# A change to a kernel

A Trainium2 kernel in raw Bass. Each change is traced through the code before it is run; then its result is given, and at the end why.

## The inputs

From the reference program:

~~~python
kernel_name = 'mk_adj_preln_d4_adj_r2_29eb0b'
~~~

The reference program's inputs, by name, type and shape:

~~~text
x: float32 [16, 512, 128]
adj: float32 [512, 512]
L0_gnn_Wg0: float32 [128, 128]
L0_gnn_bg0: float32 [128]
L0_gnn_Wg1: float32 [128, 128]
L0_gnn_bg1: float32 [128]
L0_gnn_Wih: float32 [4, 512, 128]
L0_gnn_Whh: float32 [4, 512, 128]
L0_gnn_bih: float32 [4, 512]
L0_gnn_bhh: float32 [4, 512]
L1_gnn_W: float32 [128, 128]
L1_gnn_a: float32 [256, 1]
L2_gnn_W1: float32 [256, 128]
L2_gnn_b1: float32 [256]
L2_gnn_g1: float32 [256]
L2_gnn_be1: float32 [256]
L2_gnn_W2: float32 [128, 256]
L2_gnn_b2: float32 [128]
L2_gnn_g2: float32 [128]
L2_gnn_be2: float32 [128]
L3_gnn_Wqkv: float32 [128, 384]
L3_gnn_Wo: float32 [128, 128]
~~~

## The kernel

This version passes the check below. Parts that the changes do not touch are left out, as marked.

~~~python
from contextlib import ExitStack
import concourse.bass as bass
from concourse import mybir
F32 = mybir.dt.float32
F32R = mybir.dt.float32r
ALU = mybir.AluOpType
ACT = mybir.ActivationFunctionType
P = 128
NB, T, D = 16, 512, 128
CH = T // P
SKIP = 4
HALVES = 2
EPS = 1e-5
NEG = -1e30
SLOPE = 0.2
VECS = [("bih", 16), ("bg0", 1), ("b1", 2), ("g1", 2), ("be1", 2), ("b2", 1), ("g2", 1), ("be2", 1), ("a", 2)]
COL, _at = {}, 0
for _name, _n in VECS:
    COL[_name] = _at
    _at += _n
NVEC = _at
BHH_COL = 32
class Step:
    def __init__(self, j, slot):
        self.j, self.slot = j, slot
    def has(self, lag):
        return not isinstance(self.j, int) or 0 <= self.j - lag < NB
    def b(self, lag):
        return self.j - lag
    def ring(self, lag, n):
        return (self.slot - lag) % n
    def from_(self, lag, n):
        return not isinstance(self.j, int) or self.j - lag >= n
def pipeline(eng, start, unroll, lags, step):
    for j in range(start):
        step(Step(j, j))
    with eng.Fori(0, (NB - start) // unroll) as i:
        for k in range(unroll):
            step(Step(i * unroll + (start + k), start + k))
    for j in range(NB, NB + lags):
        step(Step(j, j))
def program(nc, x, adj, Wg0, bg0, Wg1, bg1, Wih, Whh, bih, bhh, gat_W, gat_a,
            W1, b1, g1, be1, W2, b2, g2, be2, Wqkv, Wo, out):
    ctx = ExitStack()
    with ctx:
        def sb(name, shape, dt=F32):
            return ctx.enter_context(nc.sbuf_tensor(name, shape, dt))
        def sem(name):
            return ctx.enter_context(nc.semaphore(name))
        bank = [ctx.enter_context(nc.psum_tensor(f"bank{i}", [P, 512], F32)) for i in range(8)]
        X = sb("x_stream", [P, NB, CH, D])
        A = sb("adj_rows", [P, CH, T])
# ... lines 53 to 60 left out
        V = sb("vec_cols", [P, 48])
# ... lines 62 to 101 left out
        SR = sb("scratch_r", [P, 8192], F32R)
        SF = sb("scratch_f", [P, 9728])
        def carve(t, at, *dims):
            n = 1
            for d in dims:
                n *= d
            v = t[:, at:at + n]
            names = "abcd"[:len(dims)]
            if len(dims) > 1:
                v = v.rearrange(f"p ({' '.join(names)}) -> p {' '.join(names)}",
                                **{c: d for c, d in zip(names, dims)})
            return v
# ... lines 114 to 123 left out
        N = carve(SF, 0, 4, CH, D)
# ... lines 125 to 139 left out
        TG = carve(SF, 0, 2, 4, T)
        CC = carve(SF, 4096, 2, T)
        TC = carve(SF, 5120, 2, T)
        HF = carve(SF, 6144, 2, T)
        TA = carve(SF, 7168, T)
        TB = carve(SF, 7680, T)
        HT = carve(SF, 2048, T)
        AG = carve(SF, 2560, T)
        U = carve(SF, 3072, 2, CH, T)
        PT = carve(SF, 7168, CH, T)
        NT = carve(SF, 9216, T)
        OS = carve(SF, 9216, T)
# ... lines 152 to 154 left out
        RZ = carve(SF, 2048, 2, HALVES, T)
# ... lines 156 to 173 left out
        def apart(dve):
            pads.append(len(pads) % 32)
            dve.memset(pad[0:1, pads[-1]:pads[-1] + 1], 0.0)
        def ln_stats(dve, st, lag, nth):
            b, r = st.b(lag), st.ring(lag, 2)
            n = nth * NB + b
            if nth or st.from_(lag, 2):
                dve.wait_ge(ln_sums, n - 1)
            apart(dve)
            for c in range(CH):
                i = dve.bn_stats(stats[:, r, c, :], X[:, bass.ds(b, 1), c, :].rearrange("p o d -> p (o d)"))
            i.then_inc(ln_stats_done, 1)
        def ln_scale(pool, st, lag, nth):
            b, r = st.b(lag), st.ring(lag, 2)
            n = nth * NB + b
            me, vc_e, mo, vc_o = (stats[:, r, :, i] for i in (1, 2, 4, 5))
            pool.wait_ge(ln_stats_done, n + 1)
            pool.tensor_tensor(ln_d[:, :], me, mo, ALU.subtract)
            pool.tensor_tensor(ln_s[:, :], me, mo, ALU.add)
            pool.tensor_tensor(ln_q[:, :], vc_e, vc_o, ALU.add).then_inc(ln_sums, 1)
            pool.wait_ge(ln_sums, n + 1)
            pool.tensor_tensor(ln_dd[:, :], ln_d[:, :], ln_d[:, :], ALU.mult)
            pool.tensor_tensor(ln_m[:, :], ln_s[:, :], neg_half[:, :], ALU.mult)
            pool.tensor_tensor(ln_qe[:, :], ln_q[:, :], d_eps[:, :], ALU.add).then_inc(ln_square, 1)
            pool.wait_ge(ln_square, n + 1)
            pool.tensor_tensor(ln_dq[:, :], ln_dd[:, :], quarter_d[:, :], ALU.mult).then_inc(ln_quarter, 1)
            pool.wait_ge(ln_quarter, n + 1)
            pool.tensor_tensor(ln_v[:, :], ln_dq[:, :], ln_qe[:, :], ALU.add).then_inc(ln_dvar, 1)
            pool.wait_ge(ln_dvar, n + 1)
            pool.tensor_tensor(ln_p[:, :], ln_v[:, :], neg_half[:, :], ALU.pow).then_inc(ln_root, 1)
            pool.wait_ge(ln_root, n + 1)
            if nth or st.from_(lag, 2):
                pool.wait_ge(ln_normed, n - 1)
            pool.tensor_tensor(rstd[:, r, :], ln_p[:, :], sqrt_d[:, :], ALU.mult).then_inc(ln_rstd, 1)
            pool.wait_ge(ln_rstd, n + 1)
            pool.tensor_tensor(nbias[:, r, :], ln_m[:, :], rstd[:, r, :], ALU.mult).then_inc(ln_scale_ready, 1)
        def ln_apply(act, st, lag, nth, ring):
            b, r = st.b(lag), st.ring(lag, 2)
            n = nth * NB + b
            act.wait_ge(ln_scale_ready, n + 1)
            for c in range(CH):
                i = act.activation(N[:, st.ring(lag, ring), c, :],
                                   X[:, bass.ds(b, 1), c, :].rearrange("p o d -> p (o d)"),
                                   ACT.Relu, bias=nbias[:, r, c:c + 1], scale=rstd[:, r, c:c + 1])
            i.then_inc(ln_normed, 1)
        def product(pe, o, w, xv, first=True, last=True):
            pe.matmul(o, w[0], xv[0], start=first, stop=False)
            pe.matmul(o, w[0], xv[1], start=False, stop=False)
            return pe.matmul(o, w[1], xv[0], start=False, stop=last)
        def colb(t, b):
            return t[:, bass.ds(b, 1), :].rearrange("p o t -> p (o t)")
        gcn_h = sem("gcn_h_split")
        gcn_agg, gcn_agg_hi, gcn_agg_split = sem("gcn_agg"), sem("gcn_agg_hi"), sem("gcn_agg_split")
        gcn_z, gcn_z_sum, gcn_z_hi, gcn_z_split = sem("gcn_z"), sem("gcn_z_sum"), sem("gcn_z_hi"), sem("gcn_z_split")
        gcn_y, gcn_y_sum, gcn_y_hi, gcn_y_split = sem("gcn_y"), sem("gcn_y_sum"), sem("gcn_y_hi"), sem("gcn_y_split")
        gcn_o, gcn_o_hi, gcn_o_split = sem("gcn_o"), sem("gcn_o_hi"), sem("gcn_o_split")
        gcn_hh = sem("gcn_h_hi")
        ahat_tmp = sem("ahat_tmp")
        gate_mm = sem("gate_mm")
        cell_gates = sem("cell_gates")
        all_gates = sem("all_gates")
        cell_parts = sem("cell_parts")
        cell_new = sem("cell_new")
        cell_tanh = sem("cell_tanh")
        h_full, h_hi, h_split = sem("h_full"), sem("h_hi"), sem("h_split")
        def attention_events(name, events):
            return {k: sem(f"{name}_{k}") for k in events.split()}
        gat = attention_events("gat", "col t1 x_new t2 nt proj s1 s1_8 u e_top l_top bias relu v exp pt_mm pt_dve pt_act ag_mm ag "
                        "out_mm rden final")
        att = attention_events("att", "bn_in col t1 x_new t2 nt_hi nt w_hi w_split proj qt_hi qt sc u bias exp pt_mm pt_dve pt_act ag_mm ag out_mm rden final")
        l2_hi, l2_split = sem("l2_h_hi"), sem("l2_h_split")
        l2_agg, l2_agg_hi, l2_agg_split = sem("l2_agg"), sem("l2_agg_hi"), sem("l2_agg_split")
        l2_z, l2_zstats = sem("l2_z"), sem("l2_z_stats")
        bn_chain, bn_var, bn_rs, bn_ready = sem("bn_chain"), sem("bn_var"), sem("bn_rs"), sem("bn_ready")
        l2_z2, l2_relu, l2_r_hi, l2_r_split = sem("l2_z2"), sem("l2_relu"), sem("l2_r_hi"), sem("l2_r_split")
        l2_o, l2_o_hi, l2_o_stats, l2_o_split = sem("l2_o"), sem("l2_o_hi"), sem("l2_o_stats"), sem("l2_o_split")
        causal_ready, mask_ready = sem("causal_ready"), sem("mask_ready")
        out_dma = sem("out_dma")
        block = ctx.enter_context(nc.Block())
        GATES = (0, 2, 1, 3)
        def lstm_units(p):
            nb = {1: 1, 2: 2, 3: 2, 4: 4}[p]
            return nb, T // p, NB // (2 * nb)
        SUB, GAT0 = {1: 0}, {1: 0}
        for _p in range(1, SKIP + 1):
            _r = lstm_units(_p)[2]
            SUB[_p + 1] = SUB[_p] + _r * _p * 2
            GAT0[_p + 1] = GAT0[_p] + _r * 2 * (4 * _p - 1)
        def lstm_walk(p, emit):
            R_ = lstm_units(p)[2]
            emit(0)
            return R_
        def col_view(t, p, r, k, s):
            nb, nw, _ = lstm_units(p)
            v = t[:, bass.ds((r * 2 + k) * nb, nb), 0:nw * p]
            return v.rearrange("q b (w s) -> q b w s", s=p)[:, :, :, s]
        def tile_view(v, p):
            nb, nw, _ = lstm_units(p)
            return v[:, 0:nb * nw].rearrange("q (b w) -> q b w", b=nb)
        def lstm_loop(eng, body):
            for p in range(1, SKIP + 1):
                R_ = lstm_units(p)[2]
                body(p, 0)
                if R_ == 2:
                    body(p, 1)
                else:
                    with eng.Fori(1, R_) as r:
                        body(p, r)
        SETUP = ["vec", "adj", "adj", "adj", "adj", "rowsum", "colsum", "diag", "bg1", "tw", "bnw", "fold"]
        G0 = len(SETUP)
        LATE = ["deg", "dinv"] + ["ahat"] * 4 + ["wih"] * 4 + ["whh"] * 3
        @block.sync
        def _(sp):
            sp.dma_start(A[:, :, :], adj.rearrange("(c p) s -> p c s", p=P)).then_inc(in_adj, 16)
            r = 0
            for ap, n in ((bih.rearrange("l (g d) -> (l g) d", d=P), 16), (bg0.rearrange("(o d) -> o d", o=1), 1),
                          (b1.rearrange("(o d) -> o d", o=2), 2), (g1.rearrange("(o d) -> o d", o=2), 2),
                          (be1.rearrange("(o d) -> o d", o=2), 2), (b2.rearrange("(o d) -> o d", o=1), 1),
                          (g2.rearrange("(o d) -> o d", o=1), 1), (be2.rearrange("(o d) -> o d", o=1), 1),
                          (gat_a.rearrange("(k o) u -> k (o u)", k=2), 2)):
                sp.dma_start(vec_rows[r:r + n, :], ap).then_inc(in_vec, 16)
                r += n
            sp.dma_start(bhh_rows[0:16, :], bhh.rearrange("l (g d) -> (l g) d", d=P)).then_inc(in_vec, 16)
            sp.dma_start(bg1_row[:, :], bg1.rearrange("(o d) -> o d", o=1)).then_inc(in_vec, 16)
            sp.dma_start(gcn_w32[:, 0, :], Wg0).then_inc(in_gcn_w, 16)
            sp.dma_start(gcn_w32[:, 1, :], Wg1).then_inc(in_gcn_w, 16)
            xv = x.rearrange("b (c p) d -> p b c d", p=P)
            for q in range(4):
                for b in range(4 * q, 4 * q + 4):
                    sp.dma_start(X[:, b, :, :], xv[:, b, :, :]).then_inc(in_x[q], 16)
                if q == 0:
                    sp.dma_start(gat_w[:, :], gat_W).then_inc(in_small, 16)
                    sp.dma_start(wo32[:, :], Wo).then_inc(in_small, 16)
                    sp.dma_start(stage_w[:, 0, :], gat_W).then_inc(in_small, 16)
                    sp.dma_start(stage_w[:, 4:6, :], W1.rearrange("(h p) d -> p h d", p=P)).then_inc(in_small, 16)
                    sp.dma_start(stage_w[:, 6:8, :], W2.rearrange("o (h d) -> o h d", h=2)).then_inc(in_small, 16)
                    sp.dma_start(stage_w[:, 1:4, :], Wqkv.rearrange("c (k d) -> c k d", k=3)).then_inc(in_small, 16)
            sp.dma_start(wih_rows[:, :, :], Wih.rearrange("l (g p) d -> p (l g) d", p=P)).then_inc(in_lstm, 16)
            sp.dma_start(whh_rows[:, :, :], Whh[1:SKIP].rearrange("l (g p) d -> p (l g) d", p=P)).then_inc(in_lstm, 16)
            sp.wait_ge(gat["final"], NB)
            sp.dma_start(A[:, :, :], adj.rearrange("(c p) s -> p c s", p=P)).then_inc(in_adj2, 16)
            ov = out.rearrange("b (c p) d -> p b c d", p=P)
            with sp.Fori(0, NB) as b:
                sp.wait_ge(att["final"], b + 1)
                sp.dma_start(ov[:, bass.ds(b, 1), :, :], X[:, bass.ds(b, 1), :, :]).then_inc(out_dma, 16)
            sp.wait_ge(out_dma, 16 * NB)
        @block.gpsimd
        def _(pool):
            pool.memset(ones[:, :], 1.0).then_inc(consts, 1)
            pool.memset(neg_half[:, :], -0.5).then_inc(consts, 1)
            pool.memset(d_eps[:, :], D * EPS).then_inc(consts, 1)
            pool.memset(quarter_d[:, :], D / 4).then_inc(consts, 1)
            pool.memset(sqrt_d[:, :], float(D) ** 0.5).then_inc(consts, 1)
            pool.wait_ge(consts, 1)
            pool.affine_select(out=ident[:, :], in_=ones[:, :], compare_op=ALU.is_equal, fill=0.0, base=0,
                               pattern=[[-1, P]], channel_multiplier=1).then_inc(consts, 1)
            pool.wait_ge(consts, 6)
            def gcn_step(st):
                if st.has(0):
                    ln_scale(pool, st, 0, 0)
            pipeline(pool, 2, 2, 0, gcn_step)
            pool.wait_ge(deg_ready, 1)
            pool.tensor_tensor(dinv[:, :], deg[:, :], neg_half[:, :], ALU.pow).then_inc(dinv_ready, 1)
            def gat_step(st):
                if st.has(0):
                    b = st.b(0)
                    if st.from_(0, 1):
                        pool.wait_ge(gat["t1"], b)
                    pool.tensor_tensor(HT, colb(Ch, b).bitcast(F32), colb(Cl, b).bitcast(F32),
                                       ALU.add).then_inc(gat["col"], 1)
                    ln_scale(pool, st, 0, 1)
            pool.wait_ge(h_split, SUB[SKIP + 1])
            pipeline(pool, 2, 2, 0, gat_step)
            pipeline(pool, 2, 2, 0, lambda st: ln_scale(pool, st, 0, 2))
            pool.wait_ge(bn_var, 1)
            pool.tensor_tensor(brs[:, 0:2], bve[:, 0:2], neg_half[:, 0:2], ALU.pow).then_inc(bn_rs, 1)
            pool.wait_ge(in_adj2, 16)
            for c in range(CH):
                blk = A[:, c, c * P:(c + 1) * P]
                pool.affine_select(out=blk, in_=blk, compare_op=ALU.is_ge, fill=NEG, base=0,
                                   pattern=[[-1, P]], channel_multiplier=1).then_inc(causal_ready, 1)
            pool.wait_ge(bn_var, 2)
            pool.tensor_tensor(brs[:, 2:3], bve[:, 2:3], neg_half[:, 0:1], ALU.pow).then_inc(bn_rs, 1)
            def att_step(st):
                if st.has(0):
                    b = st.b(0)
                    if st.from_(0, 1):
                        pool.wait_ge(att["col"], b)
                    pool.tensor_tensor(OS, colb(Ch, b).bitcast(F32), colb(Cl, b).bitcast(F32),
                                       ALU.add).then_inc(att["bn_in"], 1)
                    ln_scale(pool, st, 0, 3)
            pool.wait_ge(l2_o_split, NB)
            pipeline(pool, 2, 2, 0, att_step)
        @block.tensor
        def _(pe):
            pe.wait_ge(consts, 6)
            def transposes4(bk, srcs):
                for i, s in enumerate(srcs):
                    mm = pe.transpose(bank[bk][:, i * P:(i + 1) * P], s, ident[:, :])
                return mm
            for g, kind in enumerate(SETUP):
                bk = bank[g % 8]
                if g >= 8:
                    pe.wait_ge(prep_done, g - 7)
                if kind == "vec":
                    pe.wait_ge(in_vec, 16 * 11)
                    pe.transpose(bk[:, 0:NVEC], vec_rows[0:NVEC, :], ident[0:NVEC, 0:NVEC])
                    mm = pe.transpose(bk[:, BHH_COL:BHH_COL + 16], bhh_rows[0:16, :], ident[0:16, 0:16])
                elif kind == "adj":
                    c = g - 1
                    if c == 0:
                        pe.wait_ge(in_adj, 16)
                    mm = transposes4(g % 8, [A[:, t, c * P:(c + 1) * P] for t in range(CH)])
                elif kind == "rowsum":
                    pe.wait_ge(prep_done, 5)
                    for c in range(CH):
                        pe.matmul(bk[:, :], ones_r[:, :], Ath[:, c, :], start=(c == 0), stop=False)
                        mm = pe.matmul(bk[:, :], ones_r[:, :], Atl[:, c, :], start=False, stop=(c == CH - 1))
                elif kind == "colsum":
                    for c in range(CH):
                        mm = pe.matmul(bk[:, :], ones[:, :], A[:, c, :], start=(c == 0), stop=(c == CH - 1))
                elif kind == "diag":
                    pe.wait_ge(diag_ready, 1)
                    mm = pe.matmul(bk[:, :], ones[:, :], diag_blocks.rearrange("p a b -> p (a b)"),
                                   start=True, stop=True)
                elif kind == "bg1":
                    mm = pe.matmul(bk[:, 0:P], ones[0:1, :], bg1_row[:, :], start=True, stop=True)
                elif kind == "tw":
                    pe.wait_ge(in_small, 16 * 6)
                    mm = transposes4(g % 8, [stage_w[:, i, :] for i in range(4)])
                elif kind == "bnw":
                    mm = transposes4(g % 8, [stage_w[:, i, :] for i in range(4, 8)])
                else:
                    pe.wait_ge(prep_done, g)
                    pe.matmul(bk[:, 0:2], tw[:, 0, :], V[:, COL["a"]:COL["a"] + 2], start=True, stop=True)
                    pe.matmul(bk[:, P:2 * P], tw[:, 1, :], tw[:, 2, :], start=True, stop=True)
                    mm = pe.matmul(bk[:, 2 * P:3 * P], tw[:, 3, :], wo32[:, :], start=True, stop=True)
                mm.then_inc(prep_mm, 1)
            pe.wait_ge(prep_done, G0)
            def gcn_step(st):
                if st.has(2):
                    b, r = st.b(2), st.ring(2, 2)
                    pe.wait_ge(gcn_h, b + 1)
                    if st.from_(2, 2):
                        pe.wait_ge(gcn_agg_split, b - 1)
                    for c in range(CH):
                        mm = product(pe, bank[r][:, :], (Hh[:, r, c, :], Hl[:, r, c, :]), (Ath[:, c, :], Atl[:, c, :]),
                                     c == 0, c == CH - 1)
                    mm.then_inc(gcn_agg, 1)
                if st.has(3):
                    b, r = st.b(3), st.ring(3, 2)
                    pe.wait_ge(gcn_agg_split, b + 1)
                    if st.from_(3, 2):
                        pe.wait_ge(gcn_z_sum, b - 1)
                    product(pe, bank[2 + r][:, :], (gcn_wh[:, 0, :], gcn_wl[:, 0, :]),
                            (Gh[:, r, :], Gl[:, r, :])).then_inc(gcn_z, 1)
                if st.has(4):
                    b, r = st.b(4), st.ring(4, 2)
                    pe.wait_ge(gcn_z_split, b + 1)
                    if st.from_(4, 2):
                        pe.wait_ge(gcn_y_sum, b - 1)
                    for c in range(CH):
                        cs = slice(c * P, (c + 1) * P)
                        mm = product(pe, bank[4 + r][:, cs], (Zh[:, r, cs], Zl[:, r, cs]),
                                     (gcn_wh[:, 1, :], gcn_wl[:, 1, :]))
                    mm.then_inc(gcn_y, 1)
                if st.has(5):
                    b, r = st.b(5), st.ring(5, 2)
                    pe.wait_ge(gcn_y_split, b + 1)
                    if st.from_(5, 1):
                        pe.wait_ge(gcn_o_split, b)
                    for c in range(CH):
                        mm = product(pe, bank[6][:, :], (Yh[:, r, c, :], Yl[:, r, c, :]), (Ath[:, c, :], Atl[:, c, :]),
                                     c == 0, c == CH - 1)
                    mm.then_inc(gcn_o, 1)
            pipeline(pe, 6, 2, 5, gcn_step)
            pe.wait_ge(gcn_o_split, NB)
            pe.wait_ge(in_lstm, 32)
            for i, kind in enumerate(LATE):
                g = G0 + i
                if i >= 8:
                    pe.wait_ge(prep_done, g - 7)
                if kind == "deg":
                    mm = transposes4(i % 8, [deg_rows[:, c * P:(c + 1) * P] for c in range(CH)])
                elif kind == "dinv":
                    pe.wait_ge(dinv_col, 1)
                    mm = transposes4(i % 8, [Th[:, 0, c * P:(c + 1) * P] for c in range(CH)])
                elif kind == "ahat":
                    c = i - 2
                    pe.wait_ge(diag_ready, 2)
                    mm = transposes4(i % 8, [diag_blocks[:, c, :] if t == c else A[:, t, c * P:(c + 1) * P]
                                             for t in range(CH)])
                elif kind == "wih":
                    mm = transposes4(i % 8, [wih_rows[:, 4 * (i - 6) + k, :] for k in range(4)])
                else:
                    mm = transposes4(i % 8, [whh_rows[:, 4 * (i - 10) + k, :] for k in range(4)])
                mm.then_inc(prep_mm, 1)
            pe.wait_ge(prep_done, G0 + len(LATE))
            def lstm_pair(p, r):
                nb, nw, _ = lstm_units(p)
                if p > 1:
                    per = 2 * (p - 1) * nb // lstm_units(p - 1)[0]
                    pe.wait_ge(h_split, SUB[p - 1] + per * (r + 1))
                for s in range(p):
                    for k in range(2):
                        q = SUB[p] + (r * p + s) * 2 + k
                        if not (p == 1 and isinstance(r, int) and r == 0):
                            pe.wait_ge(all_gates, q - 1)
                        gates = [g for g in GATES if s > 0 or g != 1]
                        xs = (col_view(Ch, p, r, k, s), col_view(Cl, p, r, k, s))
                        for g in gates:
                            o = tile_view(bank[4 * k + g], p)
                            gs = slice(g * P, (g + 1) * P)
                            mm = product(pe, o, (WXh[:, p - 1, gs], WXl[:, p - 1, gs]), xs, True, s == 0)
                            if s == 0:
                                mm.then_inc(gate_mm, 1)
                        if s > 0:
                            pe.wait_ge(h_split, q - 1)
                            hs = (tile_view(STh[:, k, :], p), tile_view(STl[:, k, :], p))
                            for g in gates:
                                o = tile_view(bank[4 * k + g], p)
                                gs = slice(g * P, (g + 1) * P)
                                product(pe, o, (WHh[:, p - 2, gs], WHl[:, p - 2, gs]), hs, False,
                                        True).then_inc(gate_mm, 1)
            lstm_loop(pe, lstm_pair)
            def back_to_rows(st, s):
                b = st.b(0)
                pe.wait_ge(s["col"], b + 1)
                if st.from_(0, 1):
                    pe.wait_ge(s["x_new"], b)
                transposes4(0, [HT[:, c * P:(c + 1) * P] for c in range(CH)]).then_inc(s["t1"], 1)
            def rows_to_col(st, s, nth):
                b, r = st.b(1), st.ring(1, 4)
                pe.wait_ge(ln_normed, nth * NB + b + 1)
                if st.from_(1, 1):
                    pe.wait_ge(s["nt"], b)
                transposes4(1, [N[:, r, c, :] for c in range(CH)]).then_inc(s["t2"], 1)
            def attend(st, s):
                b, r = st.b(4), st.ring(4, 4)
                pe.wait_ge(s["pt_act"], 2 * b + 2)
                pe.wait_ge(s["pt_dve"], 2 * b + 2)
                if st.from_(4, 1):
                    pe.wait_ge(s["final"], b)
                for c in range(CH):
                    t0 = 0 if s is gat else c * P
                    mm = pe.matmul(bank[7][:, t0:T], N[:, r, c, :], PT[:, c, t0:T], start=(c == 0), stop=(c == CH - 1))
                mm.then_inc(s["ag_mm"], 1)
            def project_out(st, s, w):
                pe.wait_ge(s["ag"], st.b(4) + 1)
                for c in range(CH):
                    mm = pe.matmul(bank[7][:, c * P:(c + 1) * P], AG[:, c * P:(c + 1) * P], w, start=True, stop=True)
                mm.then_inc(s["out_mm"], 1)
            def probs_t(st, s, c, bk):
                b = st.b(3)
                pe.wait_ge(s["exp"], 4 * b + c + 1)
                if c >= 2:
                    pe.wait_ge(s["pt_act"] if c % 2 == 0 else s["pt_dve"], 2 * b + 1)
                elif st.from_(3, 1):
                    pe.wait_ge(s["pt_act"] if c % 2 == 0 else s["pt_dve"], 2 * b)
                n = CH if s is gat else c + 1
                transposes4(bk + c % 2, [U[:, st.ring(3, 2), c, i * P:(i + 1) * P] for i in range(n)]
                            ).then_inc(s["pt_mm"], 1)
            def gat_step(st):
                if st.has(0):
                    if st.from_(0, 2):
# ... lines 539 to 565 left out
            pe.wait_ge(all_gates, SUB[SKIP + 1])
            pipeline(pe, 8, 4, 4, gat_step)
            def l2_step(st):
                if st.has(2):
# ... lines 570 to 586 left out
            pe.wait_ge(gat["final"], NB)
            pipeline(pe, 6, 2, 3, l2_step)
            def l2b_step(st):
                if st.has(0):
# ... lines 591 to 606 left out
            pe.wait_ge(l2_zstats, NB)
            pipeline(pe, 4, 2, 1, l2b_step)
            def att_step(st):
                def scores(c):
                    b, r = st.b(2), st.ring(2, 2)
                    w = (c + 1) * P
                    if c >= 2 or st.from_(2, 1):
                        pe.wait_ge(att["u"], 4 * b + c - 1)
                    q = slice(c * P, w)
                    product(pe, bank[3 + c % 2][:, 0:w], (QTh[:, r, q], QTl[:, r, q]),
                            (NTh[:, r, 0:w], NTl[:, r, 0:w])).then_inc(att["sc"], 1)
# ... lines 618 to 636 left out
                    product(pe, bank[2][:, :], (w_qkh, w_qkl), (NTh[:, r, :], NTl[:, r, :])).then_inc(att["proj"], 1)
                if st.has(2):
                    scores(2)
                if st.has(3):
                    probs_t(st, att, 1, 5)
                if st.has(2):
                    scores(3)
                if st.has(3):
                    probs_t(st, att, 2, 5)
                    probs_t(st, att, 3, 5)
            pe.wait_ge(att["w_split"], 1)
            pe.wait_ge(l2_o_split, NB)
            pipeline(pe, 8, 4, 4, att_step)
        @block.scalar
        def _(act):
            act.wait_ge(consts, 6)
            act.activation(s1x[:, 0:1], ones[:, 0:1], ACT.Tanh)
            act.activation(ones_r[:, :], ones[:, :], ACT.Copy).then_inc(prep_hi, 1)
            act.wait_ge(in_gcn_w, 32)
            act.activation(gcn_wh[:, :, :], gcn_w32[:, :, :], ACT.Copy).then_inc(prep_hi, 1)
            def copy_hi(g, bk, dst, scale=1.0):
                act.wait_ge(prep_mm, g + 1)
                act.activation(dst, bank[bk][:, :], ACT.Copy, scale=scale).then_inc(prep_hi, 1)
            for g, kind in enumerate(SETUP):
                if kind == "adj":
                    copy_hi(g, g % 8, Ath[:, g - 1, :])
                elif kind == "bnw":
                    copy_hi(g, g % 8, bn_wh[:, :, :].rearrange("p a b -> p (a b)"))
            def gcn_step(st):
                if st.has(1):
                    b = st.b(1)
                    if st.from_(1, 2):
                        act.wait_ge(gcn_h, b - 1)
                    ln_apply(act, st, 1, 0, 2)
                if st.has(2):
                    b, r = st.b(2), st.ring(2, 2)
                    act.wait_ge(gcn_agg, b + 1)
                    if st.from_(2, 2):
                        act.wait_ge(gcn_z, b - 1)
                    act.activation(Gh[:, r, :], bank[r][:, :], ACT.Copy).then_inc(gcn_agg_hi, 1)
                if st.has(3):
                    b, r = st.b(3), st.ring(3, 2)
                    act.wait_ge(gcn_z_sum, b + 1)
                    if st.from_(3, 2):
                        act.wait_ge(gcn_y, b - 1)
                    act.activation(Zh[:, r, :], T1[:, r, :], ACT.Relu).then_inc(gcn_z_hi, 1)
                if st.has(4):
                    b, r = st.b(4), st.ring(4, 2)
                    act.wait_ge(gcn_y_sum, b + 1)
                    if st.from_(4, 2):
                        act.wait_ge(gcn_o, b - 1)
                    act.activation(Yh[:, r, :, :].rearrange("p a b -> p (a b)"), T2[:, r, :],
                                   ACT.Copy).then_inc(gcn_y_hi, 1)
                if st.has(5):
                    b = st.b(5)
                    act.wait_ge(gcn_o, b + 1)
                    act.activation(colb(Ch, b), bank[6][:, :], ACT.Relu).then_inc(gcn_o_hi, 1)
            pipeline(act, 6, 2, 5, gcn_step)
            act.wait_ge(gcn_o_split, NB)
            for i, kind in enumerate(LATE):
                g = G0 + i
                if kind == "ahat":
                    c = i - 2
                    act.wait_ge(ahat_tmp, c + 1)
                    act.activation(Ath[:, c, :], Th[:, (c + 1) % 2, :], ACT.Copy).then_inc(prep_hi, 1)
                elif kind == "wih":
                    copy_hi(g, i % 8, WXh[:, i - 6, :], 1.0 if i == 6 else 0.5)
                elif kind == "whh":
                    copy_hi(g, i % 8, WHh[:, i - 10, :], 0.5)
            def lstm_pair(p, r):
                def gates(s, k):
                    q = SUB[p] + (r * p + s) * 2 + k
                    order = [g for g in GATES if s > 0 or g != 1]
                    base = GAT0[p] + r * 2 * (4 * p - 1) + (k * 3 if s == 0 else 6 + (s - 1) * 8 + k * 4)
                    if not (p == 1 and isinstance(r, int) and r == 0):
                        act.wait_ge(h_full, q - 1)
                    for n, g in enumerate(order):
                        act.wait_ge(gate_mm, base + n + 1)
                        i = act.activation(tile_view(TG[:, k, g, :], p), tile_view(bank[4 * k + g], p), ACT.Tanh,
                                           bias=lstm_bias[:, p - 1, g:g + 1], scale=1.0 if g == 2 else 0.5)
                        if n == len(order) - 2:
                            i.then_inc(cell_gates, 1)
                    i.then_inc(all_gates, 1)
                def tanh_c(s, k):
                    q = SUB[p] + (r * p + s) * 2 + k
                    act.wait_ge(cell_new, q + 1)
                    act.activation(tile_view(TC[:, k, :], p), tile_view(CC[:, k, :], p), ACT.Tanh,
                                   scale=0.5).then_inc(cell_tanh, 1)
                for s in range(p):
                    for k in range(2):
                        gates(s, k)
                        if p > 1:
                            tanh_c(s, k)
                        elif k == 1:
                            tanh_c(0, 0)
                            tanh_c(0, 1)
            lstm_loop(act, lstm_pair)
            def pt_copy(st, c, s, bk):
                b = st.b(3)
                act.wait_ge(s["pt_mm"], 4 * b + c + 1)
                if c == 0 and st.from_(3, 1):
                    act.wait_ge(s["ag_mm"], b)
                n = CH if s is gat else c + 1
                act.activation(PT[:, 0:n, c * P:(c + 1) * P],
                               bank[bk][:, 0:n * P].rearrange("p (a b) -> p a b", b=P), ACT.Copy).then_inc(s["pt_act"], 1)
            def exp_row(st, c, s):
                b, r = st.b(3), st.ring(3, 2)
                w = T if s is gat else (c + 1) * P
                if c == 0:
                    act.wait_ge(s["bias"], b + 1)
                    if s is gat:
                        act.wait_ge(s["v"], 4 * b + 4)
                    if st.from_(3, 2):
                        act.wait_ge(s["rden"], b - 1)
                act.activation(U[:, r, c, 0:w], U[:, r, c, 0:w], ACT.Exp, bias=soft_b[:, r, c:c + 1],
                               accum_out=den[:, r, c:c + 1]).then_inc(s["exp"], 1)
            def attended(st, s):
                b = st.b(4)
                act.wait_ge(s["ag_mm"], b + 1)
                if st.from_(4, 1):
                    act.wait_ge(s["out_mm"], b)
                act.activation(AG, bank[7][:, :], ACT.Copy).then_inc(s["ag"], 1)
            def gat_step(st):
                def relu_part(c):
                    b = st.b(2)
                    if c == 0:
                        act.wait_ge(gat["s1_8"], b + 1)
                    act.wait_ge(gat["u"], 4 * b + c + 1)
                    if c >= 1 or st.from_(2, 1):
                        act.wait_ge(gat["v"], 4 * b + c)
                    act.activation(bank[6][:, :], U[:, st.ring(2, 2), c, :], ACT.Relu, bias=s1x[:, c:c + 1],
                                   scale=1.0 - SLOPE).then_inc(gat["relu"], 1)
                for c in range(CH):
                    if st.has(3):
                        exp_row(st, c, gat)
                    if st.has(4) and c == 1:
                        attended(st, gat)
                    if st.has(2):
                        relu_part(c)
                    if st.has(1) and c == 1:
                        b = st.b(1)
                        act.wait_ge(gat["t2"], b + 1)
                        if st.from_(1, 1):
                            act.wait_ge(gat["proj"], b)
                        act.activation(NT, bank[1][:, :], ACT.Copy).then_inc(gat["nt"], 1)
                if st.has(3):
                    pt_copy(st, 0, gat, 4)
                    pt_copy(st, 2, gat, 4)
                if st.has(0):
                    if st.from_(0, 4):
                        act.wait_ge(gat["ag_mm"], st.b(0) - 3)
                    ln_apply(act, st, 0, 1, 4)
            act.wait_ge(h_split, SUB[SKIP + 1])
            pipeline(act, 8, 4, 4, gat_step)
            def l2_step(st):
                if st.has(1):
                    if st.from_(1, 2):
                        act.wait_ge(l2_split, st.b(1) - 1)
                    ln_apply(act, st, 1, 2, 2)
                if st.has(2):
                    b, r = st.b(2), st.ring(2, 2)
                    act.wait_ge(l2_agg, b + 1)
                    act.activation(colb(Ch, b), bank[r][:, :], ACT.Copy).then_inc(l2_agg_hi, 1)
            act.wait_ge(gat["final"], NB)
            pipeline(act, 6, 2, 3, l2_step)
            def l2b_step(st):
                if st.has(0):
                    b, r = st.b(0), st.ring(0, 2)
                    act.wait_ge(l2_z2, b + 1)
                    if st.from_(0, 2):
                        act.wait_ge(l2_r_split, b - 1)
                    for h in range(HALVES):
                        i = act.activation(RZ[:, r, h, :], bank[2 * r + h][:, :], ACT.Relu, bias=bbi[:, h:h + 1],
                                           scale=bsc[:, h:h + 1])
                    i.then_inc(l2_relu, 1)
                if st.has(1):
                    b, r = st.b(1), st.ring(1, 2)
                    act.wait_ge(l2_o, b + 1)
                    act.activation(colb(Ch, b), bank[4 + r][:, :], ACT.Copy).then_inc(l2_o_hi, 1)
            act.wait_ge(bn_ready, 1)
            pipeline(act, 4, 2, 1, l2b_step)
            def att_step(st):
                if st.has(0):
                    b = st.b(0)
                    act.wait_ge(att["bn_in"], b + 1)
                    if st.from_(0, 1):
                        act.wait_ge(att["t1"], b)
                    act.activation(HT, OS, ACT.Identity, bias=bbi[:, 2:3], scale=bsc[:, 2:3]).then_inc(att["col"], 1)
                if st.has(3):
                    exp_row(st, 0, att)
                    exp_row(st, 1, att)
                if st.has(4):
                    attended(st, att)
                if st.has(3):
                    exp_row(st, 2, att)
                if st.has(1):
                    b, r = st.b(1), st.ring(1, 2)
                    act.wait_ge(att["t2"], b + 1)
                    if st.from_(1, 2):
                        act.wait_ge(att["sc"], 4 * b - 4)
                    act.activation(NTh[:, r, :], bank[1][:, :], ACT.Copy).then_inc(att["nt_hi"], 1)
                if st.has(3):
                    exp_row(st, 3, att)
                    pt_copy(st, 0, att, 5)
                if st.has(1):
                    b, r = st.b(1), st.ring(1, 2)
                    act.wait_ge(att["proj"], b + 1)
                    act.activation(QTh[:, r, :], bank[2][:, :], ACT.Copy).then_inc(att["qt_hi"], 1)
                if st.has(3):
                    pt_copy(st, 2, att, 5)
                if st.has(0):
                    if st.from_(0, 4):
                        act.wait_ge(att["ag_mm"], st.b(0) - 3)
                    ln_apply(act, st, 0, 3, 4)
            act.wait_ge(l2_o_split, NB)
            act.activation(w_qkh, w_qk[:, :], ACT.Copy).then_inc(att["w_hi"], 1)
            act.wait_ge(bn_ready, 2)
            pipeline(act, 8, 4, 4, att_step)
        @block.vector
        def _(dve):
            n = [0]
            def then(i):
                n[0] += 1
                i.then_inc(dve_chain, 1)
                dve.wait_ge(dve_chain, n[0])
            hi = [2]
            def split_lo(dst, src, hi_ap, scale=None):
                hi[0] += 1
                dve.wait_ge(prep_hi, hi[0])
                h = hi_ap.bitcast(F32)
                if scale is None:
                    i = dve.tensor_tensor(dst, src, h, ALU.subtract)
                else:
                    i = dve.scalar_tensor_tensor(out=dst, in0=src, scalar=scale, in1=h, op0=ALU.mult, op1=ALU.subtract)
                return i
            dve.wait_ge(prep_hi, 2)
            then(dve.tensor_tensor(gcn_wl[:, :, :], gcn_w32[:, :, :], gcn_wh[:, :, :].bitcast(F32), ALU.subtract))
            dve.wait_ge(in_adj, 16)
            for c in range(CH):
                i = dve.tensor_tensor(diag_blocks[:, c, :], A[:, c, c * P:(c + 1) * P], ident[:, :], ALU.mult)
            i.then_inc(diag_ready, 1)
            for g, kind in enumerate(SETUP):
                bk = bank[g % 8][:, :]
                if kind not in ("adj", "bnw"):
                    dve.wait_ge(prep_mm, g + 1)
                if kind == "vec":
                    then(dve.tensor_copy(V[:, 0:NVEC], bk[:, 0:NVEC]))
                    then(dve.tensor_copy(V[:, BHH_COL:BHH_COL + 16], bk[:, BHH_COL:BHH_COL + 16]))
                    lb = lstm_bias[:, :, :].rearrange("p a b -> p (a b)")
                    then(dve.tensor_tensor(lb, V[:, 0:16], V[:, BHH_COL:BHH_COL + 16], ALU.add))
                    for s in (slice(0, 2), slice(3, 4)):
                        then(dve.tensor_scalar(lstm_bias[:, :, s], lstm_bias[:, :, s], 0.5, None, ALU.mult))
                    i = dve.tensor_copy(s1[:, 0:1], V[:, 0:1])
                elif kind == "adj":
                    i = split_lo(Atl[:, g - 1, :], bk, Ath[:, g - 1, :])
                elif kind == "rowsum":
                    then(dve.tensor_copy(deg_rows, bk))
                    i = dve.tensor_scalar(bias_deg, deg_rows, V[:, COL["bg0"]:COL["bg0"] + 1], None, ALU.mult)
                elif kind == "colsum":
                    dve.wait_ge(prep_done, g)
                    i = dve.tensor_tensor(deg_t, bk, deg_rows, ALU.add)
                elif kind == "diag":
                    dve.wait_ge(prep_done, g)
                    i = dve.scalar_tensor_tensor(out=deg_rows, in0=deg_t, scalar=1.0, in1=bk, op0=ALU.add,
                                                 op1=ALU.subtract)
                elif kind == "bg1":
                    i = dve.tensor_copy(bg1_all[:, :], bk[:, 0:P])
                elif kind == "tw":
                    i = dve.tensor_copy(tw.rearrange("p a b -> p (a b)"), bk)
                elif kind == "bnw":
                    i = split_lo(bn_wl[:, :, :].rearrange("p a b -> p (a b)"), bk,
                                 bn_wh[:, :, :].rearrange("p a b -> p (a b)"))
                else:
                    then(dve.tensor_copy(gat_v[:, :], bk[:, 0:2]))
                    then(dve.tensor_scalar(gat_v2[:, :], ones[:, :], gat_v[:, 1:2], None, ALU.mult))
# ... lines 912 to 914 left out
            def gcn_step(st):
# ... lines 916 to 959 left out
                if st.has(5):
                    b = st.b(5)
                    dve.wait_ge(gcn_o_hi, b + 1)
                    dve.scalar_tensor_tensor(out=colb(Cl, b), in0=bank[6][:, :], scalar=0.0,
                                             in1=colb(Ch, b).bitcast(F32), op0=ALU.max,
                                             op1=ALU.subtract).then_inc(gcn_o_split, 1)
            pipeline(dve, 6, 2, 5, gcn_step)
            for c in range(CH):
                i = dve.tensor_tensor(diag_blocks[:, c, :], A[:, c, c * P:(c + 1) * P], ident[:, :], ALU.add)
# ... lines 969 to 1038 left out
            PARTS = {1: 0}
# ... lines 1040 to 1042 left out
            def xb(b):
                return X[:, bass.ds(b, 1), :, :].rearrange("p o c d -> p (o c d)")
            def pt_copy(st, c, s, bk):
                b = st.b(3)
                dve.wait_ge(s["pt_mm"], 4 * b + c + 1)
                if c == 1 and st.from_(3, 1):
                    dve.wait_ge(s["ag_mm"], b)
                m = CH if s is gat else c + 1
                dve.tensor_copy(PT[:, 0:m, c * P:(c + 1) * P],
                                bank[bk + 1][:, 0:m * P].rearrange("p (a b) -> p a b", b=P)).then_inc(s["pt_dve"], 1)
            def add_out(st, s):
                b, r = st.b(4), st.ring(4, 2)
                dve.reciprocal(rden[:, :], den[:, r, :]).then_inc(s["rden"], 1)
                dve.wait_ge(s["rden"], b + 1)
                dve.wait_ge(s["out_mm"], b + 1)
                for c in range(CH):
                    xc = X[:, bass.ds(b, 1), c, :].rearrange("p o d -> p (o d)")
                    i = dve.scalar_tensor_tensor(out=xc, in0=bank[7][:, c * P:(c + 1) * P], scalar=rden[:, c:c + 1],
                                                 in1=xc, op0=ALU.mult, op1=ALU.add)
                i.then_inc(s["final"], 1)
            def gat_step(st):
                def u_row(c):
                    b, r = st.b(2), st.ring(2, 2)
                    dve.tensor_tensor_reduce(U[:, r, c, :], bank[2 + r][:, :], A[:, c, :], 1.0, NEG, ALU.add,
                                             ALU.max, top[:, c:c + 1]).then_inc(gat["u"], 1)
                def v_row(c):
                    b, r = st.b(2), st.ring(2, 2)
                    dve.wait_ge(gat["relu"], 4 * b + c + 1)
                    dve.scalar_tensor_tensor(out=U[:, r, c, :], in0=U[:, r, c, :], scalar=SLOPE, in1=bank[6][:, :],
                                             op0=ALU.mult, op1=ALU.add).then_inc(gat["v"], 1)
# ... lines 1073 to 1118 left out
            dve.wait_ge(h_split, SUB[SKIP + 1])
            pipeline(dve, 8, 4, 4, gat_step)
            def l2_step(st):
                if st.has(1):
# ... lines 1123 to 1145 left out
            dve.wait_ge(gat["final"], NB)
            pipeline(dve, 6, 2, 3, l2_step)
            def bn_params(lo, hi_, gain, beta, bias, k):
                w = slice(lo, hi_)
                then(dve.tensor_scalar(bve[:, w], bmv[:, w, 1], 1.0, EPS, ALU.mult, ALU.add))
                then(dve.tensor_tensor(bmb[:, w], bmv[:, w, 0], bias, ALU.add))
                dve.tensor_tensor(bsh[:, w], bias, bmb[:, w], ALU.subtract).then_inc(bn_var, 1)
                dve.wait_ge(bn_var, k)
                dve.wait_ge(bn_rs, k)
                then(dve.tensor_tensor(bsc[:, w], brs[:, w], gain, ALU.mult))
                then(dve.tensor_tensor(bms[:, w], bsh[:, w], bsc[:, w], ALU.mult))
                dve.tensor_tensor(bbi[:, w], bms[:, w], beta, ALU.add).then_inc(bn_ready, 1)
# ... lines 1158 to 1162 left out
            def l2b_step(st):
# ... lines 1164 to 1172 left out
                if st.has(1):
# ... lines 1174 to 1178 left out
                    dve.tensor_tensor(colb(Cl, b), bank[4 + r][:, :], colb(Ch, b).bitcast(F32),
                                      ALU.subtract).then_inc(l2_o_split, 1)
            pipeline(dve, 4, 2, 1, l2b_step)
            dve.wait_ge(l2_o_stats, NB)
            then(dve.bn_aggr(bmv[:, 2, :], bst2[:, :, :].rearrange("p b s -> p (b s)")))
            bn_params(2, 3, V[:, COL["g2"]:COL["g2"] + 1], V[:, COL["be2"]:COL["be2"] + 1],
                      V[:, COL["b2"]:COL["b2"] + 1], 2)
            def att_step(st):
                def u_row(c):
                    b, r = st.b(2), st.ring(2, 2)
                    w = (c + 1) * P
                    dve.wait_ge(att["sc"], 4 * b + c + 1)
                    if c == 0 and st.from_(2, 2):
                        dve.wait_ge(att["pt_mm"], 4 * b - 4)
                    apart(dve)
                    dve.tensor_tensor_reduce(U[:, r, c, 0:w], bank[3 + c % 2][:, 0:w], A[:, c, 0:w], 1.0, NEG,
                                             ALU.add, ALU.max, top[:, c:c + 1]).then_inc(att["u"], 1)
                def low(dst, bk, high):
                    return dve.tensor_tensor(dst, bank[bk][:, :], high.bitcast(F32), ALU.subtract)
# ... lines 1198 to 1231 left out
            dve.wait_ge(causal_ready, CH)
            pipeline(dve, 8, 4, 4, att_step)
INPUTS = ["x", "adj", "L0_gnn_Wg0", "L0_gnn_bg0", "L0_gnn_Wg1", "L0_gnn_bg1", "L0_gnn_Wih", "L0_gnn_Whh",
          "L0_gnn_bih", "L0_gnn_bhh", "L1_gnn_W", "L1_gnn_a", "L2_gnn_W1", "L2_gnn_b1", "L2_gnn_g1", "L2_gnn_be1",
          "L2_gnn_W2", "L2_gnn_b2", "L2_gnn_g2", "L2_gnn_be2", "L3_gnn_Wqkv", "L3_gnn_Wo"]
def kernel(**inputs):
# ... lines 1238 to 1242 left out
    for name in INPUTS:
        a = np.ascontiguousarray(inputs[name])
        arrays[f"in_{name}"] = a
        args.append(nc.dram_tensor(f"in_{name}", a.shape, mybir.dt.from_np(a.dtype), kind="ExternalInput").ap())
    args.append(nc.dram_tensor("out_x", (NB, T, D), F32, kind="ExternalOutput").ap())
# ... lines 1248 to 1251 left out
~~~

## The check

Each version is built for the chip and then run in the instruction-level simulator with its race detector on. The run must end, and the outputs must be finite and agree with the reference within bounds. A version can fail by a data race, a semaphore race, a deadlock, NaN or inf, wrong values, a read of memory that it has not written, or a refusal by the build. The simulator fills memory that was never written with NaN and refuses most reads of bytes that still belong to an earlier tile.

## Change 1, to the kernel above

~~~diff
--- before.py
+++ after.py
@@ -341,9 +341,10 @@
                         pool.wait_ge(gat["t1"], b)
                     pool.tensor_tensor(HT, colb(Ch, b).bitcast(F32), colb(Cl, b).bitcast(F32),
                                        ALU.add).then_inc(gat["col"], 1)
-                    ln_scale(pool, st, 0, 1)
+                if st.has(1):
+                    ln_scale(pool, st, 1, 1)
             pool.wait_ge(h_split, SUB[SKIP + 1])
-            pipeline(pool, 2, 2, 0, gat_step)
+            pipeline(pool, 3, 2, 1, gat_step)
             pipeline(pool, 2, 2, 0, lambda st: ln_scale(pool, st, 0, 2))
             pool.wait_ge(bn_var, 1)
             pool.tensor_tensor(brs[:, 0:2], bve[:, 0:2], neg_half[:, 0:2], ALU.pow).then_inc(bn_rs, 1)
@@ -361,9 +362,10 @@
                         pool.wait_ge(att["col"], b)
                     pool.tensor_tensor(OS, colb(Ch, b).bitcast(F32), colb(Cl, b).bitcast(F32),
                                        ALU.add).then_inc(att["bn_in"], 1)
-                    ln_scale(pool, st, 0, 3)
+                if st.has(1):
+                    ln_scale(pool, st, 1, 3)
             pool.wait_ge(l2_o_split, NB)
-            pipeline(pool, 2, 2, 0, att_step)
+            pipeline(pool, 3, 2, 1, att_step)
         @block.tensor
         def _(pe):
             pe.wait_ge(consts, 6)
@@ -769,11 +771,11 @@
                 for c in range(CH):
                     if st.has(3):
                         exp_row(st, c, gat)
-                    if st.has(4) and c == 1:
-                        attended(st, gat)
                     if st.has(2):
                         relu_part(c)
-                    if st.has(1) and c == 1:
+                    if st.has(4) and c == 2:
+                        attended(st, gat)
+                    if st.has(1) and c == 0:
                         b = st.b(1)
                         act.wait_ge(gat["t2"], b + 1)
                         if st.from_(1, 1):
~~~

### Trace

1. The diff, hunk by hunk.
 - Pool `gat_step`: `ln_scale(pool, st, 0, 1)` becomes `ln_scale(pool, st, 1, 1)` under its own `if st.has(1)`. It touches `stats`, `rstd`, `nbias`, the `ln_*` temporaries and the `ln_*` semaphores.
 - Pool gat pipeline call: `(2, 2, 0)` becomes `(3, 2, 1)`. This changes trip counts, and through them `HT` and `gat["col"]`.
 - Pool `att_step`: the same lag change with `nth` 3, beside `OS` and `att["bn_in"]`.
 - Pool att pipeline call: the same `(3, 2, 1)`.
 - Scalar `gat_step`: `attended` moves from c == 1, before `relu_part`, to c == 2, after it. The `NT` copy moves from c == 1 to c == 0. These touch bank 7, `AG`, bank 1, `NT`, and `gat["ag"]` and `gat["nt"]`.

2. Lagged `ln_scale`, ring indices. `st.ring(1, 2)` is `(slot - 1) % 2`.
 - Prologue: j = 1 gives b = 0, slot 0; j = 2 gives b = 1, slot 1.
 - Loop: `Step(i * unroll + (start + k), start + k)` has slots 3 and 4. At j = 3, b = 2 and the ring is 0; at j = 4, b = 3 and the ring is 1. With i = 2, j = 7 gives b = 6 and ring 0.
 - The parity of b and the ring agree, so Pool reads the slot of `stats` that the rule `ring(lag, 2)` assigns to block b. The ring is consistent.

3. Does the lag let a statistics slot be overwritten early? DVE's `ln_stats` waits `ln_sums >= n - 1`. The increment sits on the third reader in `ln_scale`.
 - For n = 18 (gat b = 2), the value 17 means that the sums of n = 16 have completed.
 - The first two sums are earlier Pool instructions, and the `ln_d` and `ln_s` reads touch the same partitions per core. The Trainium skill says each core k serves its own partitions 16k to 16k+15 and that completion needs all eight cores, so the third completion covers the earlier shares on each core's in-order stream.
 - `rstd` is guarded by `pool.wait_ge(ln_normed, n - 1)`, which is indexed by n, not by step. The lag leaves this intact.

4. Can the new Pool order block in the first trips?
 - At j = 0 Pool writes `HT` for block 0 and raises `gat["col"]` to 1.
 - At j = 1 it waits `gat["t1"] >= 1`. PE's `back_to_rows` for block 0 waits `col >= 1` and supplies that.
 - Pool then writes `HT` for block 1 and runs `ln_scale` with n = 16, waiting `ln_stats_done >= 17`.
 - ACT's `ln_apply` for b = 0 waits `ln_scale_ready >= 17`, which comes from that call.
 - PE's `rows_to_col` for block 0 waits `ln_normed >= 17`, with lag 1. Whichever of the two PE calls comes first in step 1, Pool's need at j = 1 is only `t1 >= 1`, from PE step 0. These printed waits form no cycle at the start.

5. The gat pipeline call, run by hand. `pipeline` runs `for j in range(start)`, then `eng.Fori(0, (NB - start) // unroll)`, then `for j in range(NB, NB + lags)`.
 - With start = 3, unroll = 2, lags = 1, the prologue covers j = 0, 1, 2.
 - The loop makes (16 - 3) // 2 = 6 trips. Trip 0 covers j = 3, 4; trip 3 covers j = 9, 10; trip 5 covers j = 13, 14.
 - The tail covers j = 16 only.
 - The old call had (16 - 2) // 2 = 7 trips, covering j = 2 to 15 with no remainder.
 - The question is who runs j = 15. Neither the loop nor the tail does.

6. What the missing step should have done. Step j = 15 holds `HT` for block 15 with its `gat["col"]` increment, and `ln_scale` for block 14 (n = 30).
 - The tail at j = 16 has `st.has(0)` false, since 16 is not below NB. `st.has(1)` is true, so it runs `ln_scale` for b = 15, n = 31.
 - So `gat["col"]` stops at 15, and the `ln_scale` calls in this phase are n = 16 to 29 and then 31.

7. Does another increment fill the gap? The printed `gat["col"]` increment is the one in Pool's step.
 - PE's `back_to_rows` for block 15 runs `pe.wait_ge(s["col"], b + 1)`, that is, `>= 16`. The count is 15, so this wait is never met.
 - ACT's `ln_apply` for b = 14 runs `act.wait_ge(ln_scale_ready, n + 1)`, that is, `>= 31`. After n = 29 the value is 30, and the missing call was to make it 31.

8. Could Pool's tail call supply that 31st increment? It first runs `pool.wait_ge(ln_stats_done, 32)`.
 - Even past that, its own increment raises `ln_sums` from 30 to 31, and the following `pool.wait_ge(ln_sums, n + 1)` asks for 32. The count can no longer reach it.
 - Pool therefore stops before incrementing `ln_scale_ready`. ACT stays on 31, so `ln_normed` stalls at 30 and PE's `rows_to_col` for block 14, which needs 31, cannot proceed either. The stall needs no special schedule.

9. The att call has the same arithmetic: j = 15 skipped, so `att["bn_in"]` would stop at 15 against ACT's `>= 16`. It lies behind `gat["final"]` reaching NB, which step 8 prevents, so it is not met.

10. ACT reorder, memory. `attended` writes `AG` at columns 2560 to 3071 of `SF`; `U` begins at 3072 and `HT` ends at 2559.
 - It keeps `ag_mm >= b + 1` and `out_mm >= b`.
 - The `NT` copy keeps `t2 >= b + 1` and `proj >= b`. These are semaphore orders, so the move opens no conflicting access in the printed lines.

11. ACT reorder, blocking. `attended` now stands behind `relu_part(2)`, which waits `gat["v"] >= 4b + 2`.
 - DVE's `v_row` order against `add_out`, which waits `out_mm`, is in left-out lines of `gat_step`. So a stall from this hunk alone is undecided.
 - It would have the same kind of outcome as step 8.

12. Weighing. Certain on every schedule: the Pool gat pipeline drops step 15, and the `gat["col"] >= 16` and `ln_sums >= 32` waits have no producer. No earlier race or bad read appears in the changed lines. The possible ACT-order stall ranks below it and ends the same way. The forecast is a hang in the graph-attention phase, near blocks 14 and 15.

Verdict before the run: it deadlocks (chance of passing: 2 in 100).

### Result

The version deadlocked.

~~~text
DeadlockException: Deadlock detected!
simulate(): machine quiescent with 15 timeline(s) still parked — deadlock:
  Core 0: ACT waits for PL, PL waits for DVE, DVE waits for ACT.
  The program has branches, so an instruction said to be still to come may never run.
  Core 0: ACT is stuck at I-9278 (FusedRegOps, just before kernel.py:215): ln_scale_ready (Sem127) is 30 and 
~~~

## Trying a fix

Steps 5 to 8 found this. ACT's `ln_scale_ready` is 30 where block 14 needs 31, because `pipeline(pool, 3, 2, 1, gat_step)` skips j = 15. The message is cut after that 30. Step 9's attention call has the same odd remainder. Both need an even remainder, as start 4 gives.

~~~diff
--- before.py
+++ after.py
@@ -345,5 +345,5 @@
                     ln_scale(pool, st, 1, 1)
             pool.wait_ge(h_split, SUB[SKIP + 1])
-            pipeline(pool, 3, 2, 1, gat_step)
+            pipeline(pool, 4, 2, 1, gat_step)
             pipeline(pool, 2, 2, 0, lambda st: ln_scale(pool, st, 0, 2))
             pool.wait_ge(bn_var, 1)
@@ -366,5 +366,5 @@
                     ln_scale(pool, st, 1, 3)
             pool.wait_ge(l2_o_split, NB)
-            pipeline(pool, 3, 2, 1, att_step)
+            pipeline(pool, 4, 2, 1, att_step)
         @block.tensor
         def _(pe):
~~~

Start 4 leaves 12 steps in six trips, so j = 4 to 15 run in the loop and 16 in the tail; every block is added and scaled once, with ring parity kept. ACT's count of 30 shows that the reordered graph phase ran through block 13. The remaining risk is the attention phase, not reached before, where left-out DVE lines could oppose the lag. Its printed waits show no cycle, so a pass is likely. Chance of passing: 90 in 100.

The patched version passed the check.

The run confirms both start values together; no run tested the attention hunk alone, and the patched version was not run on a chip. The patch cures the fault and gives up neither the lag nor the ACT reorder. The forecast's "ran through block 13" is too wide: the count shows `ln_scale` done through block 13, while ACT, at the end of step 14, had reached `attended` only for block 10.

## Why change 1 failed

The rule comes from the code of `pipeline`: its trip count is a floor division, and its tail starts at NB wherever the loop stopped, so `NB - start` must be a multiple of `unroll`. Before the change, start 2 left 14 steps, an even count. A chip would likely hang too (not run): the Trainium skill's page on debugging hangs lists unsatisfiable semaphore waits as a cause.

The trace in hindsight. The forecast was right. Step 5 decided it by counting the trips; steps 6 to 8 followed the loss to ACT's wait. In step 8 the tail's first wait, `ln_stats_done` at 32, is likely where Pool parked, as PL waits for DVE; the `ln_sums` shortfall described after it lay further on. Step 11 rested on left-out lines and left a stall from the ACT reorder undecided; the patched version keeps that reorder and passes, so in the simulator it does not deadlock. The second loss, named in step 9, was not reached by the failing run; the patched version removes it by starting the attention pipeline at 4.

To carry over. When a pipeline's start, unroll or lag is changed, check that the steps left after the prologue divide by the unroll, and list which step indices the prologue, loop and tail cover; a floor division silently drops the remainder and its semaphore increments.
